# A change to a kernel

A Trainium2 kernel in raw Bass. Each change is traced through the code before it is run; then its result is given, and at the end why.

## The inputs

The reference program's inputs, by name, type and shape:

~~~text
x: float32 [4, 512, 512]
ctx_1024: float32 [4, 512, 256]
fside_BxSx2_0: float32 [4, 512, 2]
L0_attn_Wq: float32 [512, 512]
L0_attn_Wk: float32 [512, 512]
L0_attn_Wv: float32 [512, 512]
L0_attn_Wbeta: float32 [16, 512]
L0_attn_Wg1: float32 [32, 512]
L0_attn_Wg2: float32 [512, 32]
L0_attn_g_norm: float32 [512]
L0_attn_Wo: float32 [512, 512]
L0_xattn_in_proj_w: float32 [512, 256]
L0_xattn_conv_w: float32 [512, 1, 4]
L0_xattn_conv_b: float32 [512]
L0_xattn_x_proj_w: float32 [48, 512]
L0_xattn_dt_proj_w: float32 [512, 16]
L0_xattn_dt_proj_b: float32 [512]
L0_xattn_A_log: float32 [512, 16]
L0_xattn_D: float32 [512]
L0_ffn_up_weight: float32 [2048, 512]
L0_ffn_down_weight: float32 [512, 2048]
L0_ffn_up_scale: float32 [2048]
L0_ffn_down_scale: float32 [512]
L0_ffn_output_scale: float32 [1]
L1_attn_w_qkv: float32 [512, 1536]
L1_attn_b_qkv: float32 [1536]
L1_attn_pool_q: float32 [4, 512]
L1_attn_w_lm_qkv: float32 [512, 1536]
L1_attn_b_lm_qkv: float32 [1536]
L1_attn_w_lm_out: float32 [512, 512]
L1_attn_b_lm_out: float32 [512]
L1_attn_w_l2t_q: float32 [512, 512]
L1_attn_b_l2t_q: float32 [512]
L1_attn_w_l2t_out: float32 [512, 512]
L1_attn_b_l2t_out: float32 [512]
L1_attn_w_lm_kv: float32 [512, 1024]
L1_attn_b_lm_kv: float32 [1024]
L1_attn_w_out: float32 [512, 512]
L1_attn_b_out: float32 [512]
L1_attn_w_gate: float32 [512, 32]
L1_attn_b_gate: float32 [32]
L1_xattn_Wq: float32 [512, 512]
L1_xattn_Wkv: float32 [256, 1024]
L1_xattn_Wout: float32 [512, 512]
L1_xattn_bout: float32 [512]
L1_ffn_w1: float32 [1408, 512]
L1_ffn_w2: float32 [1408, 512]
L1_ffn_w3: float32 [512, 1408]
~~~

## The kernel

This version passes the check below. Parts that the changes do not touch are left out, as marked.

~~~python
from contextlib import ExitStack
import numpy as np
import concourse.bass as bass
from concourse import mybir
F32 = mybir.dt.float32
BF16 = mybir.dt.bfloat16
F32R = mybir.dt.float32r
ALU = mybir.AluOpType
ACT = mybir.ActivationFunctionType
AX = mybir.AxisListType
P = 128
B, L, D = 4, 512, 512
T = L // P
C = D // P
# ... lines 15 to 46 left out
    def at(self, name, k=None):
        per = self.s.per.get(name, 1)
        k = per if k is None else k
        return self.s[name], self.b * per + (self.s.base(name) + k)
# ... lines 51 to 57 left out
    def up(self, name, by=1):
        sem = self.s[name]
        self.s.risen[name] += by
        self.s.total[name] = self.s.total.get(name, 0) + by * (1 if isinstance(self.b, int) else B)
        if self.name == "pool" and by == 16:
            self.s.by_pool_dma.add(name)
        return sem, by
# ... lines 65 to 71 left out
class Ring:
    def __init__(self, stage, ps, first, count, plan, width=1):
        self.stage, self.ps, self.first, self.count, self.width = stage, ps, first, count, width
# ... lines 75 to 80 left out
    def bank(self, name):
        at = self.first + self.index[name] % self.count * self.width
        return self.ps[:, at, :] if self.width == 1 else self.ps[:, at:at + self.width, :]
    def at_free(self, pe, name):
# ... lines 85 to 87 left out
        else:
            last = max(j for j in range(len(self.by)) if j % self.count == i)
            eng, k = self.by[last][0], 0
        return pe.at(f"{self.stage}_emptied_by_{eng}", k)
    def at_filled(self, eng, name):
        return eng.at(f"{self.stage}_filled", self.index[name] + 1)
    def at_emptied(self, eng, name):
        by, k = self.by[self.index[name]]
        return eng.at(f"{self.stage}_emptied_by_{by}", k)
# ... lines 97 to 102 left out
    def empty(self, eng, name):
        rise = eng.up(f"{self.stage}_emptied_by_{eng.name}")
        assert (eng.name, eng.s.risen[f"{self.stage}_emptied_by_{eng.name}"]) == self.by[self.index[name]], name
        return rise
class Arena:
    def __init__(self, tensor, start=0, place=None):
        self.t, self.at, self.place = tensor, start, place
# ... lines 110 to 129 left out
        self.at = at
def spread(ap, axis, n):
    a = ap.unsqueeze(axis)
    shape = list(a.shape)
    shape[axis] = n
    return a.broadcast_to(shape)
# ... lines 136 to 141 left out
        ps = ring.bank(("xT", t))
# ... lines 143 to 148 left out
        ps = ring.bank((name, t))
        act.e.activation(
            dst[:, :, t * P:(t + 1) * P], ps.rearrange("p (c n) -> p c n", c=C), ACT.Copy).then_inc(*ring.empty(act, (name, t)))
def pe_project(pe, ring, name, lhsT, rhs, chunks, n=BANK, first=None):
    pe.e.wait_ge(*ring.at_free(pe, name))
    ps = ring.bank(name)
# ... lines 155 to 162 left out
    ps = ring.bank(name)
# ... lines 164 to 232 left out
        for at in reads:
# ... lines 234 to 246 left out
class Delta(Stage):
# ... lines 248 to 253 left out
    G, E = 4, 2
    Q, NQ = 32, 4
    PAIRS = B * 2
    N = T * 8
    STEPS = T * NQ
    def __init__(self, io, carve, ps, x_in, x_out):
        s = self
        s.io, s.x_in, s.x_out, s.ps = io, x_in, x_out, ps
        W = s.E * P
        s.wq, s.wk, s.wv, s.xT = (carve(C, D) for _ in range(4))
# ... lines 264 to 270 left out
        s.m_strict, s.m_causal = carve(s.Q), carve(s.Q)
        s.id32 = carve(s.Q, s.Q)
        s.ogT = carve(C, L)
        s.g1 = carve(L)
        s.beta = carve(T, s.H)
        s.K = carve(2, T, W)
        s.ss, s.oss = carve(T, 8), carve(T, 8)
        s.KT, s.KZ = carve(s.E, L), carve(s.E, s.G, L)
        s.QT = carve(2, s.E, L)
        s.mb, s.A = carve(s.N, s.Q), carve(s.N, s.Q)
        s.PT = carve(2, s.N, s.Q)
        s.sq, s.osq = (v.rearrange("p (t h) j -> p t (h j)", t=T) for v in (s.A, s.mb))
        s.p32, s.t32, s.prod = carve(s.Q, s.Q), carve(s.Q, s.Q), carve(s.Q * s.Q // 4)
        s.DT = carve(s.N, P)
        s.bk, s.bv, s.xv = carve(T, W), carve(T, W), carve(T, W)
        s.WT = carve(s.E, L)
# ... lines 287 to 291 left out
        s.ring = Ring("delta", ps, 0, 6, list(s.plan()))
        s.ws, s.sum = ps[:, 6, :], ps[:, 7, :W]
# ... lines 294 to 331 stand in the diff
        sp.e.dma_start(s.x[:, 0], s.x_in[0].rearrange("(t p) d -> p t d", p=P)).then_inc(*sp.up("delta_x", 16))
        load_weight(sp, w, s.wk, io["A_WkT"])
        load_weight(sp, w, s.wb, io["A_WbT"])
        load_weight(sp, w, s.wg1, io["A_Wg1T"])
        for dst, src in ((s.wg2[:s.HD, :], "A_Wg2T"), (s.gn, "A_gn"), (s.bm, "c_block32"), (s.gm, "c_group32"),
                         (s.m_strict, "c_strict32"), (s.m_causal, "c_causal32"), (s.id32, "c_id32")):
# ... lines 338 to 340 left out
    def sp_all(self, sp):
        s = self
        for p in range(-1, s.PAIRS + 1):
            n = p + 1
            if n < s.PAIRS:
# ... lines 346 to 359 left out
    def pieces(self, n):
        return range(5 * (n - 1), min(5 * n, self.PIECES)) if n else range(0)
# ... lines 362 to 373 left out
    def act_piece(self, act, k):
        s = self
        act.e.wait_ge(*act.on("delta_raw", 0, 16 * (k + 1)))
        if k:
            act.e.wait_ge(*act.on("delta_signs_stored", 0, 16 * k))
        act.e.activation(s.sg, s.raw, ACT.Sign).then_inc(*act.up("delta_signed"))
# ... lines 380 to 385 left out
    def sp_cut(self, sp, n):
# ... lines 387 to 389 left out
        sp.e.wait_ge(*s.ring.at_emptied(sp, ("A", n, 1)))
        for q in range(s.NQ):
            r = slice(s.Q * q, s.Q * q + s.Q)
            sp.e.dma_start(s.io["d_a"][q].rearrange("n i j -> i n j"), s.A[r]).then_inc(*sp.up("delta_cut", 16))
# ... lines 394 to 397 left out
    def sp_inverse(self, sp, n):
        s = self
        if n:
            sp.e.wait_ge(*sp.on("delta_dt", n - 1))
            sp.e.wait_ge(*s.ring.at_filled(sp, ("XV", n - 1, 1)))
# ... lines 403 to 421 left out
    def pool_all(self, pool):
        s, e = self, pool.e
        for n in range(1, s.PAIRS):
# ... lines 425 to 427 left out
            for j in range(s.Q - 1):
# ... lines 429 to 431 left out
                e.tensor_tensor(pr, spread(s.t32[:, :a, j], 2, m), spread(s.p32[:, a:, j], 1, a), ALU.mult).then_inc(*pool.up_step("delta"))
                pool.e.wait_ge(*pool.at_step("delta"))
                ins = e.tensor_tensor(s.t32[:, :a, a:], s.t32[:, :a, a:], pr, ALU.subtract)
                if j < s.Q - 2:
# ... lines 436 to 438 left out
        s.next.pool_front(pool, s.ring, s.ring.at_filled(pool, ("PT", s.PAIRS - 1, s.E - 1)))
    def pe_before(self, pe):
        pe.e.wait_ge(*pe.at_all("delta_weights"))
    def pe_all(self, pe):
        s = self
# ... lines 444 to 469 stand in the diff
        pe.e.wait_ge(*pe.on("delta_x", b))
        for t in range(T):
            pe.e.wait_ge(*R.at_free(pe, ("xT", b, t)))
            ps = R.bank(("xT", b, t))
# ... lines 474 to 479 stand in the diff
        for t in range(T):
# ... lines 481 to 496 stand in the diff
        s, e, R = self, pe.e, self.ring
        pe.e.wait_ge(*pe.on("delta_dt", p))
        pe.e.wait_ge(*pe.on("delta_bk", p))
        for c in range(s.E):
            pe.e.wait_ge(*R.at_free(pe, ("WT", p, c)))
            ps = R.bank(("WT", p, c))
            for t in range(T):
                for g in range(s.G):
                    at = c * s.G + g
                    ins = e.matmul(ps[g * s.HD:(g + 1) * s.HD, t * P:(t + 1) * P], s.bk[:, t, at * s.HD:(at + 1) * s.HD],
                                   s.DT[:, t * 8 + at, :], start=True, stop=True)
            ins.then_inc(*R.fill(pe, ("WT", p, c)))
        pe.e.wait_ge(*R.at_emptied(pe, ("V", p, 1)))
        for h in range(2):
            pe.e.wait_ge(*R.at_free(pe, ("XV", p, h)))
            ps = R.bank(("XV", p, h)).rearrange("p (t w) -> p t w", t=2)
            for t in range(2):
                for at in range(8):
                    w = slice(at * s.HD, (at + 1) * s.HD)
                    for q in range(s.NQ):
                        r = slice(q * s.Q, (q + 1) * s.Q)
                        ins = e.matmul(ps[r, t, w], s.DT[r, (2 * h + t) * 8 + at, r], s.bv[r, 2 * h + t, w], start=True, stop=True)
            ins.then_inc(*R.fill(pe, ("XV", p, h)))
    def pe_og(self, pe, p):
        s, R = self, self.ring
        pe.e.wait_ge(*pe.on("delta_og", p))
        for c in range(s.E):
# ... lines 524 to 527 left out
            ins.then_inc(*R.fill(pe, ("OT", p, c)))
    def pe_out(self, pe, b):
        s, R = self, self.ring
# ... lines 531 to 537 stand in the diff
            pe.e.wait_ge(*R.at_free(pe, ("KT", n, c)))
            ps = R.bank(("KT", n, c))
# ... lines 540 to 551 stand in the diff
            at = t * P + q * s.Q
            ins = pe.e.matmul(ps[q * s.Q:(q + 1) * s.Q, t * P:(t + 1) * P].rearrange("p (g j) -> p g j", g=s.G),
                              s.KT[:, c, at:at + s.Q], s.KZ[:, c, :, at:at + s.Q], start=True, stop=True)
# ... lines 555 to 560 stand in the diff
            for t in range(2):
                for k in range(C):
# ... lines 563 to 565 left out
            ins.then_inc(*R.fill(pe, ("V", n, h)))
            yield
        for c in range(s.E):
            pe.e.wait_ge(*R.at_free(pe, ("Q", n, c)))
            ps = R.bank(("Q", n, c))
            at = cols.start + c * P
            for k in range(C):
                ins = e.matmul(ps, s.wq[:, k, at:at + P], s.xT[:, k, :], start=(k == 0), stop=(k == C - 1))
                if k < C - 1:
# ... lines 575 to 588 stand in the diff
            pe.e.wait_ge(*pe.on("delta_q_split", n, (c + 1) * s.G))
            pe.e.wait_ge(*R.at_free(pe, ("PT", n, c)))
            for t in range(T):
                ins = s.pe_blocks(pe, R.bank(("PT", n, c)), c, t)
                if t == 1:
# ... lines 594 to 599 stand in the diff
            t, q = divmod(i, s.NQ)
            rows = slice(q * s.Q, (q + 1) * s.Q)
            if i == 0:
                pe.e.wait_ge(*R.at_emptied(pe, ("WT", p, 1)))
            else:
                pe.e.wait_ge(*pe.on("delta_s", p, i))
                for c in range(s.E):
                    at = (t % 2 * s.E + c) * P
                    ins = e.matmul(s.ws[rows, at:at + P], s.WT[:, c, i * s.Q:(i + 1) * s.Q], s.S[:, i, c * P:(c + 1) * P], start=True, stop=True)
                ins.then_inc(*pe.up("delta_ws"))
            if t and q == 0:
                s.pe_o(pe, p, t - 1)
# ... lines 612 to 621 left out
    def pe_o(self, pe, p, t):
        s, e, R = self, pe.e, self.ring
        name = ("o", p, t // 2)
        if t % 2 == 0:
            pe.e.wait_ge(*R.at_free(pe, name))
            if t == 0:
                pe.e.wait_ge(*R.at_emptied(pe, ("Q", p, 1)))
                pe.e.wait_ge(*R.at_emptied(pe, ("PT", p, 1)))
                pe.e.wait_ge(*pe.at_all("delta_zeros"))
        pe.e.wait_ge(*pe.on("delta_dl", p, (t + 1) * s.NQ))
        ps = R.bank(name).rearrange("p (t w) -> p t w", t=2)[:, t % 2]
        for c in range(s.E):
            for q in range(s.NQ):
                i = t * s.NQ + q
                e.matmul(ps[q * s.Q:(q + 1) * s.Q, c * P:(c + 1) * P], s.QT[:, p % 2, c, i * s.Q:(i + 1) * s.Q], s.S[:, i, c * P:(c + 1) * P],
                         start=(t % 2 == 0 and c == 0), stop=False, skip_group_check=True)
        for at in range(8):
            w = slice(at * s.HD, (at + 1) * s.HD)
            for q in range(s.NQ):
                ins = e.matmul(ps[q * s.Q:(q + 1) * s.Q, w], s.PT[:, p % 2, t * 8 + at, :], s.dl[:, t % 2, q, w],
                               start=False, stop=True, skip_group_check=True)
        if t % 2 == 0:
            ins.then_inc(*pe.up("delta_o"))
        else:
            ins.then_inc(*R.fill(pe, name))
    def act_before(self, act):
        act.e.wait_ge(*act.at_all("delta_weights"))
    def act_all(self, act):
        s = self
# ... lines 651 to 694 stand in the diff
        e.activation(s.g1[:s.HD, :], R.bank(("g1", b))[:s.HD, :], ACT.Copy).then_inc(*R.empty(act, ("g1", b)))
    def act_k(self, act, n):
        s, e, R = self, act.e, self.ring
        if n >= 2:
            act.e.wait_ge(*act.on("delta_upd", n - 2))
        for h in range(2):
            act.e.wait_ge(*R.at_filled(act, ("K", n, h)))
            e.activation(s.K[:, n % 2, 2 * h:2 * h + 2].rearrange("p t w -> p (t w)"), R.bank(("K", n, h)), ACT.Silu).then_inc(*R.empty(act, ("K", n, h)))
        act.e.wait_ge(*R.at_emptied(act, ("K", n, 1)))
        if n:
            act.e.wait_ge(*act.on("delta_cut", n - 1))
        e.activation(s.sq, s.K[:, n % 2], ACT.Square).then_inc(*act.up("delta_sq"))
    def act_triangles(self, act, p):
        s, e, R = self, act.e, self.ring
        if p:
            act.e.wait_ge(*act.on("delta_dl", p - 1))
        for c in range(s.E):
            act.e.wait_ge(*R.at_filled(act, ("WT", p, c)))
            e.activation(s.WT[:, c, :], R.bank(("WT", p, c)), ACT.Copy).then_inc(*R.empty(act, ("WT", p, c)))
        for h in range(2):
            act.e.wait_ge(*R.at_filled(act, ("XV", p, h)))
            e.activation(s.xv[:, 2 * h:2 * h + 2].rearrange("p t w -> p (t w)"), R.bank(("XV", p, h)), ACT.Copy).then_inc(*R.empty(act, ("XV", p, h)))
    def act_og(self, act, p):
        s, R = self, self.ring
        if p % 2 == 0 and p:
            act.e.wait_ge(*R.at_filled(act, ("y", p // 2 - 1, T - 1)))
        for c in range(s.E):
            at = p % 2 * s.E + c
            act.e.wait_ge(*R.at_filled(act, ("OT", p, c)))
            act.e.mul(s.ogT[:, at, :], R.bank(("OT", p, c)), s.gn[:, at:at + 1]).then_inc(*R.empty(act, ("OT", p, c)))
    def act_split_k(self, act, n):
        s, e, R = self, act.e, self.ring
        if n:
            act.e.wait_ge(*R.at_filled(act, ("PT", n - 1, 1)))
        for c in range(s.E):
            act.e.wait_ge(*R.at_filled(act, ("KT", n, c)))
            ps = R.bank(("KT", n, c))
# ... lines 732 to 747 stand in the diff
            for g in range(s.G):
                e.mul(s.KZ[:, c, g, :], s.QT[:, n % 2, c, :], s.gm[:, g:g + 1]).then_inc(*act.up("delta_q_split"))
            for k in pieces[2 + c:3 + c]:
                s.act_piece(act, k)
        if n >= 2:
            act.e.wait_ge(*R.at_emptied(act, ("o", n - 2, 1)))
        for h in range(2):
            act.e.wait_ge(*R.at_filled(act, ("G", n, h)))
            e.activation(s.gate[:, n % 2, 2 * h:2 * h + 2].rearrange("p t w -> p (t w)"), R.bank(("G", n, h)), ACT.Sigmoid).then_inc(*R.empty(act, ("G", n, h)))
        for k in pieces[4:]:
            s.act_piece(act, k)
    def act_og_square(self, act, p):
# ... lines 760 to 762 left out
        if p + 1 < s.PAIRS:
            act.e.wait_ge(*s.ring.at_emptied(act, ("A", p + 1, 1)))
# ... lines 765 to 768 left out
    def dve_inverse(self, dve):
# ... lines 770 to 772 left out
        for j in range(s.Q - 1):
# ... lines 774 to 776 left out
            e.tensor_tensor(pr, spread(s.t32[:, :a, j], 2, m), spread(s.p32[:, a:, j], 1, a), ALU.mult).then_inc(*dve.up_step(st))
            dve.e.wait_ge(*dve.at_step(st))
            ins = e.tensor_tensor(s.t32[:, :a, a:], s.t32[:, :a, a:], pr, ALU.subtract)
            if j < s.Q - 2:
# ... lines 781 to 783 left out
    def dve_all(self, dve):
        s = self
        for p in range(-1, s.PAIRS + 1):
            n = p + 1
            front, back = n < s.PAIRS, 0 <= p < s.PAIRS
# ... lines 789 to 796 stand in the diff
            if p == s.PAIRS - 1:
# ... lines 798 to 807 stand in the diff
                dve.b = 0
            for i in range(s.STEPS):
                if back:
                    s.dve_step(dve, p, i)
# ... lines 812 to 823 stand in the diff
                s.dve_gated(dve, p, 1)
    def dve_beta(self, dve, b):
        s = self
        dve.e.wait_ge(*s.ring.at_emptied(dve, ("beta", b)))
        dve.e.tensor_scalar(s.beta, s.beta, 2.0, None, ALU.mult).then_inc(*dve.up("delta_beta"))
        dve.e.wait_ge(*dve.on("delta_beta", b))
    def heads(self, n):
# ... lines 831 to 842 stand in the diff
        e.reciprocal(s.ss, s.ss).then_inc(*dve.up_step(st))
# ... lines 844 to 859 stand in the diff
            dve.e.wait_ge(*s.ring.at_filled(dve, ("WT", n - 1, 1)))
        dve.e.wait_ge(*dve.on("delta_k_unit", n))
        w = lambda v: v.rearrange("p t (h d) -> p t h d", d=s.HD)
        dve.e.tensor_tensor(w(s.bk), w(s.K[:, n % 2]), spread(s.beta[:, :, s.heads(n)], 3, s.HD), ALU.mult).then_inc(*dve.up("delta_bk"))
    def dve_beta_v(self, dve, n, h):
        s, R = self, self.ring
        if n:
            dve.e.wait_ge(*R.at_filled(dve, ("XV", n - 1, 1)))
        dve.e.wait_ge(*R.at_filled(dve, ("V", n, h)))
        w = lambda v: v.rearrange("p t (h d) -> p t h d", d=s.HD)
        ps = R.bank(("V", n, h)).rearrange("p (t w) -> p t w", t=2)
        dve.e.tensor_tensor(w(s.bv[:, 2 * h:2 * h + 2]), w(ps), spread(s.beta[:, 2 * h:2 * h + 2, s.heads(n)], 3, s.HD), ALU.mult).then_inc(*R.empty(dve, ("V", n, h)))
    def dve_causal(self, dve, n, c):
        s, R = self, self.ring
# ... lines 874 to 876 left out
        ps = R.bank(("PT", n, c)).rearrange("p (t h j) -> p t h j", t=T, h=s.G)
        out = s.PT[:, n % 2].rearrange("p (t h) j -> p t h j", t=T)[:, :, c * s.G:(c + 1) * s.G, :]
        dve.e.tensor_tensor(out, ps, spread(spread(s.m_causal, 1, s.G), 1, T), ALU.mult).then_inc(*R.empty(dve, ("PT", n, c)))
    def dve_step(self, dve, p, i):
        s, e, R = self, dve.e, self.ring
        t, q = divmod(i, s.NQ)
        rows = slice(q * s.Q, (q + 1) * s.Q)
        W = s.E * P
        if i == 0:
            dve.e.wait_ge(*dve.at_all("delta_zeros"))
            dve.e.wait_ge(*R.at_emptied(dve, ("XV", p, 1)))
# ... lines 888 to 897 left out
        if i < s.STEPS - 1:
# ... lines 899 to 901 left out
            e.tensor_tensor(s.S[:, i + 1, :].rearrange("p (c v) -> p c v", c=s.E), s.sum.rearrange("p (c v) -> p c v", c=s.E),
                            spread(s.bm, 1, s.E), ALU.mult).then_inc(*dve.up("delta_s"))
    def dve_gated(self, dve, p, h):
        s, R = self, self.ring
# ... lines 906 to 911 left out
        ps = R.bank(("o", p, h)).rearrange("p (t w) -> p t w", t=2)
# ... lines 913 to 920 left out
    def dve_og_scale(self, dve, p):
# ... lines 922 to 926 left out
        e.tensor_tensor(og, og, spread(s.oss, 3, s.HD), ALU.mult).then_inc(*dve.up("delta_og"))
    def dve_residual(self, dve, b):
        s, R = self, self.ring
# ... lines 930 to 938 left out
class Scan(Stage):
# ... lines 940 to 942 left out
    N, R, K = 16, 16, 4
    CC = 2
    W = 2
    G = 8
# ... lines 947 to 961 left out
        s.io, s.x_in, s.x_out, s.ps = io, x_in, x_out, ps
        s.pad, s.early_from = s.K - 1, carve.at
        s.wi, s.ctx, s.wk = carve(s.CC, D), carve(s.CC, s.pad + L), carve(s.K, s.CC, len(s.PE_CONV) * P)
        s.up = carve(len(s.POOL_CONV), s.pad + L)
        s.taps = carve(s.K, L)
        s.dead = (s.early_from, carve.at)
        s.wx, s.cw, s.cb, s.dtb, s.A, s.Dp = carve(C, s.R + 2 * s.N), carve(C, s.K), carve(C), carve(C), carve(C, s.N), carve(C)
# ... lines 969 to 976 left out
        s.dt, s.xd, s.wdt = carve(2, C, L), carve(L), carve(D)
# ... lines 978 to 1002 left out
    def sp_early(self, sp):
        s, io, w = self, self.io, "scan_weights"
        load_weight(sp, w, s.wi, io["B_inT"])
        for k in range(s.CC):
            sp.e.dma_start(s.wk[:, :, k], io["B_convR"].partition_broadcast(P).rearrange("p (k n) -> p k n", k=s.K)).then_inc(*sp.up(w, 16))
# ... lines 1008 to 1016 left out
    def sp_front(self, sp, ring):
        s = self
        sp.e.wait_ge(*ring.at_emptied(sp, ("xd",)))
        sp.e.dma_start(s.io["d_bc"][0].rearrange("a n l -> (a n) l"), s.xd[s.R:s.R + 2 * s.N, :]).then_inc(*sp.up("scan_bc_kept", 16))
# ... lines 1021 to 1036 left out
    def pe_front(self, pe, ring):
# ... lines 1038 to 1040 left out
        for c in range(C):
# ... lines 1042 to 1046 left out
            for tap in taps:
                for k in range(s.CC):
# ... lines 1049 to 1053 left out
                    last = tap in (None, s.K - 1) and k == s.CC - 1
# ... lines 1055 to 1059 left out
        pe.e.wait_ge(*ring.at_free(pe, ("xd",)))
        m = s.R + 2 * s.N
        for c in range(C):
            pe.e.wait_ge(*pe.on("scan_u", 0, c + 1))
            ins = e.matmul(ring.bank(("xd",))[:m], s.wx[:, c, :], s.u[:, 0, c, :], start=(c == 0), stop=(c == C - 1))
            if c == C - 1:
                ins.then_inc(*ring.fill(pe, ("xd",)))
            yield
    def act_front(self, act, ring):
# ... lines 1069 to 1080 left out
        act.e.wait_ge(*ring.at_filled(act, ("xd",)))
        act.e.activation(s.xd[:m, :], ring.bank(("xd",))[:m, :], ACT.Copy).then_inc(*ring.empty(act, ("xd",)))
# ... lines 1083 to 1094 left out
    def act_before(self, act):
        act.e.wait_ge(*act.at_all("scan_weights"))
        act.e.activation(self.A, self.A, ACT.Exp).then_inc(*act.up("scan_exp_a"))
    def dve_before(self, dve):
# ... lines 1099 to 1101 left out
        dve.e.tensor_scalar(s.A, s.A, -1.0, None, ALU.mult).then_inc(*dve.up("scan_a"))
# ... lines 1103 to 1128 left out
        bank = s.in_bank(c)
# ... lines 1130 to 1159 left out
    def pool_add_tap(self, pool, b, c, k):
# ... lines 1161 to 1163 left out
        last = k == s.K - 1
# ... lines 1165 to 1191 left out
    def act_xd(self, act, b):
# ... lines 1193 to 1197 left out
        act.e.activation(s.xd[:m, :], s.ps[:m, s.FRONT, :], ACT.Copy).then_inc(*act.up("scan_xd"))
    def sp_keep_bc(self, sp, b):
# ... lines 1200 to 1202 left out
        sp.e.dma_start(s.io["d_bc"][b].rearrange("a n l -> (a n) l"), s.xd[s.R:s.R + 2 * s.N, :]).then_inc(*sp.up("scan_bc_kept", 16))
# ... lines 1204 to 1216 left out
    def pe_dt(self, pe, b, c):
# ... lines 1218 to 1221 left out
        pe.e.wait_ge(*(pe.on("scan_xd", b - 1) if b else s.before.at_emptied(pe, ("xd",))))
# ... lines 1223 to 1225 left out
        pe.e.matmul(s.soft_bank(b, c), s.wdt[:32, c * P:(c + 1) * P], s.xd[:32, :], start=True, stop=True).then_inc(*pe.up("scan_raw"))
# ... lines 1227 to 1272 left out
    def dve_drive(self, dve, b, c, g):
# ... lines 1274 to 1283 left out
        dve.e.tensor_tensor(s.h[:, i % s.HS].rearrange("p (w l) -> p w l", w=s.W), spread(s.ps[:, s.DTU, :], 1, s.W), s.bc[turn % s.SLOTS][:, 0], ALU.mult).then_inc(*dve.up("scan_driven"))
    def act_decay(self, act, b, c, g):
# ... lines 1286 to 1295 left out
        for w in range(s.W):
            n = g * s.W + w
            act.e.activation(s.dA[:, i % 2, w, 1:], s.dt[:, b % 2, c, 1:], ACT.Exp, scale=s.A[:, c, n:n + 1]).then_inc(*act.up("scan_decay"))
# ... lines 1299 to 1313 left out
    def pe_sum(self, pe, b, c, g):
# ... lines 1315 to 1325 left out
        for w in range(s.W):
            last = g == s.G - 1 and w == s.W - 1
# ... lines 1328 to 1360 left out
        bank = s.ps[:, s.TAIL if b < B - 1 else t, :]
# ... lines 1362 to 1540 left out
        s.up = [first[:, 0], first[:, 1], second[:, 0], second[:, 1]]
# ... lines 1542 to 1548 left out
        s.ring = Ring("sign", ps, 0, 8, list(s.plan()))
# ... lines 1550 to 1613 left out
        s, R = self, self.ring
# ... lines 1615 to 1622 left out
        s, e, R = self, pe.e, self.ring
# ... lines 1624 to 1628 left out
        ps = R.bank(("up", b, m))
# ... lines 1630 to 1634 left out
        s, e, R = self, pe.e, self.ring
        pe.e.wait_ge(*R.at_free(pe, ("y", b, t)))
        ps = R.bank(("y", b, t))
# ... lines 1638 to 1644 left out
        s, R = self, self.ring
# ... lines 1646 to 1650 left out
        s, R = self, self.ring
# ... lines 1652 to 1668 left out
        s, e, R = self, act.e, self.ring
# ... lines 1670 to 1697 left out
        s, R = self, self.ring
# ... lines 1699 to 1702 left out
        ps = R.bank(("xT", b, t)).rearrange("p (c n) -> p c n", c=C)
# ... lines 1704 to 1706 left out
        e.tensor_tensor(low, ps, high.bitcast(F32), ALU.subtract).then_inc(*R.empty(dve, ("xT", b, t)))
    def dve_h(self, dve, b, m):
        s, R = self, self.ring
# ... lines 1710 to 1713 left out
        s, e, R = self, dve.e, self.ring
# ... lines 1715 to 1732 left out
        s, e, R = self, dve.e, self.ring
# ... lines 1734 to 1748 left out
        s, e, R = self, dve.e, self.ring
# ... lines 1750 to 1776 left out
class Landmark(Stage):
# ... lines 1778 to 1783 left out
    N, NG = C * T, 2 * T
# ... lines 1785 to 1817 left out
        s.xT, s.raw, s.sw, s.m1 = carve(C, L), carve(2, L), carve(2, L), carve(L)
# ... lines 1819 to 1823 left out
        s.v, s.QT, s.KT = carve(2, T, D), carve(2, C, L), carve(2, C, L)
# ... lines 1825 to 1839 left out
        s.ring = Ring("landmark", ps, 0, 7, [e for step in s.steps for e in s.entries(*step)])
# ... lines 1841 to 1851 left out
        for k, front in enumerate(s.FIRST_FRONT):
# ... lines 1853 to 1883 left out
        elif chain in ("pool_v", "read_v", "ls"):
            yield from (((chain, b, i), "dve") for i in range(2))
        elif chain and chain not in ("pool_w", "read_w"):
# ... lines 1887 to 1968 left out
        for n, (phase, b, k, chain, front) in enumerate(s.steps):
# ... lines 1970 to 2000 left out
    def pool_scale(self, pool, b, i):
# ... lines 2002 to 2004 left out
        pool.e.tensor_tensor(p, p, spread(s.ls[:, i % 3], 2, s.S), ALU.mult).then_inc(*pool.up("landmark_scaled"))
# ... lines 2006 to 2037 left out
        for phase, b, k, chain, front in s.steps:
# ... lines 2039 to 2059 left out
        s, e, R = self, pe.e, self.ring
# ... lines 2061 to 2084 left out
        ps = R.bank(name)
# ... lines 2086 to 2096 left out
        s, e, R = self, pe.e, self.ring
# ... lines 2098 to 2100 left out
        ps = R.bank(rows)
# ... lines 2102 to 2106 left out
        s, e, R = self, pe.e, self.ring
# ... lines 2108 to 2111 left out
        s, e, R = self, pe.e, self.ring
# ... lines 2113 to 2125 left out
    def pe_landmarks(self, pe, step, b):
        s, e, R = self, pe.e, self.ring
# ... lines 2128 to 2130 left out
        KT = s.KT[:, b % 2]
# ... lines 2132 to 2139 left out
        elif step in ("pool_T", "read_T"):
# ... lines 2141 to 2145 left out
        elif step in ("pool_v", "read_v"):
            s.pe_pool_values(pe, step, b)
            return
        elif step in s.SMALL:
# ... lines 2150 to 2160 left out
        elif step in ("lv", "gv"):
# ... lines 2162 to 2205 left out
        s, e, R = self, pe.e, self.ring
# ... lines 2207 to 2213 left out
        ps = R.bank(("s", b, i)).rearrange("p (h k) -> p h k", h=s.HC)
# ... lines 2215 to 2220 left out
        s, R = self, self.ring
        pe.e.wait_ge(*R.at_free(pe, name))
        ps = R.bank(name)
# ... lines 2224 to 2235 left out
        ps = s.ro.bank(name)
# ... lines 2237 to 2246 left out
        s, e, R = self, pe.e, self.ring
# ... lines 2248 to 2274 left out
        s, e, R = self, pe.e, self.ring
        for phase, b, k, chain, front in s.steps:
# ... lines 2277 to 2302 left out
        s, e, R = self, act.e, self.ring
# ... lines 2304 to 2321 left out
        s, e, R = self, act.e, self.ring
# ... lines 2323 to 2326 left out
        elif step in ("pool_T", "read_T"):
# ... lines 2328 to 2358 left out
        s, R = self, self.ring
# ... lines 2360 to 2373 left out
        s, e, R = self, act.e, self.ring
# ... lines 2375 to 2395 left out
        for phase, b, k, chain, front in s.steps:
# ... lines 2397 to 2427 left out
        s, e, R, st = self, dve.e, self.ring, "landmark"
# ... lines 2429 to 2458 left out
        s, e, R, st, w = self, dve.e, self.ring, "landmark", step[:4]
# ... lines 2460 to 2471 left out
        s, e, R, st = self, dve.e, self.ring, "landmark"
# ... lines 2473 to 2486 left out
        s, R = self, self.ring
# ... lines 2488 to 2491 left out
        s, e, R, st = self, dve.e, self.ring, "landmark"
# ... lines 2493 to 2498 left out
        s, e, R = self, dve.e, self.ring
        name = (step, b)
        dve.e.wait_ge(*R.at_filled(dve, name))
        ps = R.bank(name)[:, :C * s.NL].rearrange("p (c n) -> p c n", c=C)
        if step in ("lk", "gk"):
            s.dve_landmark_k(dve, name, ps, s.blk if step == "lk" else s.bgk)
        elif step in ("lq", "l2q"):
# ... lines 2506 to 2522 left out
        s, e, R, st = self, dve.e, self.ring, "landmark"
# ... lines 2524 to 2527 left out
        elif step in ("pool_T", "read_T"):
# ... lines 2529 to 2534 left out
        elif step in s.SMALL:
            s.dve_rows(dve, step, b)
        elif step in ("lv", "gv"):
# ... lines 2538 to 2570 left out
        s, e, R = self, dve.e, self.ring
# ... lines 2572 to 2597 left out
        s, e, R, st = self, dve.e, self.ring, "landmark"
# ... lines 2599 to 2629 left out
        s, e, R = self, dve.e, self.ring
# ... lines 2631 to 2648 left out
        for phase, b, k, chain, front in s.steps:
# ... lines 2650 to 2669 left out
class Cross(Stage):
    name, pool_works, unrolled, PLACED = "cross", True, True, True
    H, DH = 32, 16
    CC = 2
    Q_PARTS = (0, 0, 1)
    K_PARTS = (0, 1, 0)
    N = 3 * 16
    UNITS, HU = 4 * B, 8
    G = 4
    KEYS = L // P
    STEPS = HU * T
    PAIRS = STEPS // 2
# ... lines 2682 to 2692 left out
        s.io, s.x_in, s.x_out, s.ps = io, x_in, x_out, ps
        s.V, s.E = carve(s.SLOTS, T, s.HU, s.VW), carve(2, s.G, L)
# ... lines 2695 to 2704 left out
        s.wo, s.half_pi, s.xT = carve(C, D), carve(1), carve(C, L)
# ... lines 2706 to 2758 left out
    def pieces(self, step):
        return [(name, k, len(steps)) for name, steps in self.misc for k, at in enumerate(steps) if at == step]
# ... lines 2761 to 3012 left out
    def pe_all(self, pe):
        s = self
        for i in s.iterations():
            for step in range(s.PAIRS):
# ... lines 3017 to 3023 left out
                if step % 2 == 0:
                    g, k, _ = s.head((2 * step - 4) % s.STEPS)
# ... lines 3026 to 3083 left out
    def act_av(self, act, u, g):
        s = self
        act.e.wait_ge(*s.rav.at_filled(act, (u, g)))
        last = (u, 0) if g else (u - 1, 1)
# ... lines 3088 to 3410 left out
def build(nc, io, per):
    with ExitStack() as ctx:
# ... lines 3413 to 3432 left out
        def _(e):
# ... lines 3434 to 3444 left out
        def _(e):
# ... lines 3446 to 3455 left out
        def _(e):
# ... lines 3457 to 3466 left out
        def _(e):
# ... lines 3468 to 3477 left out
        def _(e):
# ... lines 3479 to 3580 left out
~~~

## The check

Each version is built for the chip and then run in the instruction-level simulator with its race detector on. The run must end, and the outputs must be finite and agree with the reference within bounds. A version can fail by a data race, a semaphore race, a deadlock, NaN or inf, wrong values, a read of memory that it has not written, or a refusal by the build. The simulator fills memory that was never written with NaN and refuses most reads of bytes that still belong to an earlier tile. The race detector takes semaphore waits and drains, with what follows from them, as order. Queue order serves between TensorE's matmuls and transposes, except in the row-tile case below; on another engine it does not order a compute instruction's write after an earlier compute instruction's read, whatever the distance. It also counts as data races, when nothing orders them, two engines on one PSUM bank and 32-partition quadrant, reads included; two matmuls from different row tiles of one tiling mode into one bank and quadrant; and two Pool instructions in which different Q7 cores both read or both write the same 16 partitions, the cores being counted from each operand's start partition. A wait on an engine's compute instruction covers its earlier compute instructions. Most reads of SBUF or PSUM bytes last written under another tensor's name are refused, padding included.

## Change 1, to the kernel above

~~~diff
--- before.py
+++ after.py
@@ -294,38 +294,54 @@
     def turns(self, name):
         return 1 if name in self.ONCE + self.RING else B if name in self.TURNS else self.PAIRS
     def plan(self):
+        yield from ((("xT", 0, t), "act") for t in range(T))
+        yield from ((("K", 0, h), "act") for h in range(2))
+        yield ("beta", 0), "act"
         for p in range(-1, self.PAIRS + 1):
             n = p + 1
-            front, back = n < self.PAIRS, 0 <= p < self.PAIRS
-            if front and n % 2 == 0:
-                yield from ((("xT", n // 2, t), "act") for t in range(T))
-                yield from (((name, n // 2), "act") for name in ("beta", "g1"))
+            front, back, even = n < self.PAIRS, 0 <= p < self.PAIRS, p % 2 == 0
+            triangles = [((name, p, i), "act") for name in ("WT", "XV") for i in range(2)]
+            if back and not even:
+                yield from triangles
             if front:
-                yield from ((("K", n, h), "act") for h in range(2))
-            if back:
-                yield from (((name, p, i), "act") for name in ("WT", "XV") for i in range(2))
+                yield from ((("KT", n, e), "act") for e in range(2))
             if p >= 1:
                 yield from ((("OT", p - 1, e), "act") for e in range(2))
-                if p % 2 == 0:
+                if even:
                     yield from ((("y", p // 2 - 1, t), "dve") for t in range(T))
+            if p == -1:
+                yield ("g1", 0), "act"
             if front:
-                yield from ((("KT", n, e), "act") for e in range(2))
                 yield from ((("A", n, e), "dve") for e in range(2))
+            if back and even:
+                yield from triangles
+            if p == self.PAIRS - 1:
+                yield from ((("in", c), "act") for c in range(2))
+                yield ("o", p, 0), "dve"
+                yield from ((("in", c), "act") for c in range(2, C))
+                yield ("xd",), "act"
+                yield ("o", p, 1), "dve"
+            elif front:
+                tokens = even and n + 1 < self.PAIRS
                 yield from ((("V", n, h), "dve") for h in range(2))
-                yield from ((("Q", n, e), "act") for e in range(2))
-            last = p == self.PAIRS - 1
-            if last:
-                yield from ((("in", c), "act") for c in range(2))
-            if back:
-                yield ("o", p, 0), "dve"
-            if front:
+                yield ("Q", n, 0), "act"
+                if back and not even:
+                    yield ("o", p, 0), "dve"
+                yield ("Q", n, 1), "act"
+                if back and even:
+                    yield ("o", p, 0), "dve"
+                if tokens:
+                    yield from ((("xT", (n + 1) // 2, t), "act") for t in range(T))
                 yield from ((("G", n, h), "act") for h in range(2))
                 yield from ((("PT", n, e), "dve") for e in range(2))
-            if last:
-                yield from ((("in", c), "act") for c in range(2, C))
-                yield ("xd",), "act"
-            if back:
-                yield ("o", p, 1), "dve"
+                if n + 1 < self.PAIRS:
+                    yield ("K", n + 1, 0), "act"
+                if back:
+                    yield ("o", p, 1), "dve"
+                if n + 1 < self.PAIRS:
+                    yield ("K", n + 1, 1), "act"
+                if tokens:
+                    yield from (((name, (n + 1) // 2), "act") for name in ("beta", "g1"))
     def sp_before(self, sp):
         s, io, w = self, self.io, "delta_weights"
         sp.e.dma_start(s.ident, io["c_masks"][:, 0, :]).then_inc(*sp.up(w, 16))
@@ -444,26 +460,39 @@
         for p in range(-1, s.PAIRS + 1):
             n = p + 1
             front, back = n < s.PAIRS, 0 <= p < s.PAIRS
+            if p == -1:
+                for _ in s.pe_tokens(pe, 0):
+                    pass
+                for _ in s.pe_k(pe, 0):
+                    pass
+                s.pe_beta(pe, 0)
+            if back and p % 2:
+                s.pe_triangles(pe, p)
             if front:
-                if n % 2 == 0:
-                    s.pe_tokens(pe, n // 2)
-                s.pe_k(pe, n)
-            if back:
-                s.pe_triangles(pe, p)
+                s.pe_keys(pe, n)
             if p >= 1:
                 s.pe_og(pe, p - 1)
                 if p % 2 == 0:
                     s.pe_out(pe, p // 2 - 1)
-            if front:
-                s.pe_gram(pe, n)
             if p == -1:
+                s.pe_g1(pe, 0)
+            if front and p % 2 == 0:
+                for _ in s.pe_gram(pe, n):
+                    pass
+            if back and p % 2 == 0:
+                s.pe_triangles(pe, p)
+            if p == -1:
+                for _ in s.pe_gram(pe, n):
+                    pass
                 pe.e.wait_ge(*pe.at_all("delta_late"))
             fill = s.pe_fill(pe, n) if front else s.next.pe_front(pe, s.ring) if p < s.PAIRS else iter(())
             if back:
                 s.pe_chain(pe, p, fill)
+                if front:
+                    s.pe_o(pe, p, T - 1)
             for _ in fill:
                 pass
-            if back:
+            if back and not front:
                 s.pe_o(pe, p, T - 1)
     def pe_tokens(self, pe, b):
         s, e, R = self, pe.e, self.ring
@@ -474,6 +503,10 @@
             for c in range(C):
                 ins = e.transpose(ps[:, c * P:(c + 1) * P], s.x[:, b % 2, t, c * P:(c + 1) * P], s.ident)
             ins.then_inc(*R.fill(pe, ("xT", b, t)))
+            if t % 2:
+                yield
+    def pe_beta(self, pe, b):
+        s, e, R = self, pe.e, self.ring
         pe.e.wait_ge(*R.at_emptied(pe, ("xT", b, T - 1)))
         pe.e.wait_ge(*R.at_free(pe, ("beta", b)))
         ps = R.bank(("beta", b))
@@ -481,16 +514,22 @@
             for k in range(C):
                 ins = e.matmul(ps[:, t * s.H:(t + 1) * s.H], s.xT[:, k, t * P:(t + 1) * P], s.wb[:, k, :], start=(k == 0), stop=(k == C - 1))
         ins.then_inc(*R.fill(pe, ("beta", b)))
+    def pe_g1(self, pe, b):
+        s, R = self, self.ring
         pe_project(pe, R, ("g1", b), lambda k: s.wg1[:, k, :], lambda k: s.xT[:, k, :], C)
     def pe_k(self, pe, n):
         s, R, cols = self, self.ring, self.columns(n)
+        pe.e.wait_ge(*R.at_emptied(pe, ("xT", n // 2, T - 1)))
         for h in range(2):
             pe.e.wait_ge(*R.at_free(pe, ("K", n, h)))
             ps = R.bank(("K", n, h)).rearrange("p (t w) -> p t w", t=2)
             for t in range(2):
                 for k in range(C):
                     ins = pe.e.matmul(ps[:, t], s.xT[:, k, (2 * h + t) * P:(2 * h + t + 1) * P], s.wk[:, k, cols], start=(k == 0), stop=(k == C - 1))
+                    if k == 1 or (k == C - 1 and t == 0):
+                        yield
             ins.then_inc(*R.fill(pe, ("K", n, h)))
+            yield
     def columns(self, n):
         return slice(n % 2 * self.E * P, (n % 2 + 1) * self.E * P)
     def pe_triangles(self, pe, p):
@@ -531,7 +570,7 @@
         pe.e.wait_ge(*R.at_emptied(pe, ("OT", 2 * b + 1, 1)))
         for t in range(T):
             pe_project(pe, R, ("y", b, t), lambda k: s.ogT[:, k, t * P:(t + 1) * P], lambda k: s.wo[:, k, :], C)
-    def pe_gram(self, pe, n):
+    def pe_keys(self, pe, n):
         s, e, R = self, pe.e, self.ring
         pe.e.wait_ge(*pe.on("delta_k_unit", n))
         for c in range(s.E):
@@ -540,12 +579,17 @@
             for t in range(T):
                 ins = e.transpose(ps[:, t * P:(t + 1) * P], s.K[:, n % 2, t, c * P:(c + 1) * P], s.ident)
             ins.then_inc(*R.fill(pe, ("KT", n, c)))
+    def pe_gram(self, pe, n):
+        s, R = self, self.ring
         for c in range(s.E):
             pe.e.wait_ge(*R.at_emptied(pe, ("KT", n, c)))
             pe.e.wait_ge(*R.at_free(pe, ("A", n, c)))
             for t in range(T):
                 ins = s.pe_blocks(pe, R.bank(("A", n, c)), c, t)
+                if t == 1:
+                    yield
             ins.then_inc(*R.fill(pe, ("A", n, c)))
+            yield
     def pe_blocks(self, pe, ps, c, t):
         s = self
         for q in range(s.NQ):
@@ -555,6 +599,9 @@
         return ins
     def pe_fill(self, pe, n):
         s, e, R, cols = self, pe.e, self.ring, self.columns(n)
+        tokens = n % 2 and n + 1 < s.PAIRS
+        if n and n % 2 == 0:
+            yield from s.pe_gram(pe, n)
         for h in range(2):
             pe.e.wait_ge(*R.at_free(pe, ("V", n, h)))
             ps = R.bank(("V", n, h)).rearrange("p (t w) -> p t w", t=2)
@@ -575,14 +622,14 @@
                     yield
             ins.then_inc(*R.fill(pe, ("Q", n, c)))
             yield
+        if tokens:
+            yield from s.pe_tokens(pe, (n + 1) // 2)
         pe.e.wait_ge(*R.at_emptied(pe, ("g1", n // 2)))
         for h in range(2):
             pe.e.wait_ge(*R.at_free(pe, ("G", n, h)))
             ps = R.bank(("G", n, h)).rearrange("p (t w) -> p t w", t=2)
             for t in range(2):
                 ins = e.matmul(ps[:, t], s.g1[:s.HD, (2 * h + t) * P:(2 * h + t + 1) * P], s.wg2[:s.HD, cols], start=True, stop=True)
-                if t == 0:
-                    yield
             ins.then_inc(*R.fill(pe, ("G", n, h)))
             yield
         for c in range(s.E):
@@ -594,6 +641,11 @@
                     yield
             ins.then_inc(*R.fill(pe, ("PT", n, c)))
             yield
+        if n + 1 < s.PAIRS:
+            yield from s.pe_k(pe, n + 1)
+        if tokens:
+            s.pe_beta(pe, (n + 1) // 2)
+            s.pe_g1(pe, (n + 1) // 2)
     def pe_chain(self, pe, p, fill):
         s, e, R = self, pe.e, self.ring
         for i in range(s.STEPS):
@@ -651,44 +703,58 @@
         for p in range(-1, s.PAIRS + 1):
             n = p + 1
             front, back = n < s.PAIRS, 0 <= p < s.PAIRS
-            if front:
-                if n % 2 == 0:
-                    s.act_tokens(act, n // 2)
-                s.act_k(act, n)
+            tokens = p % 2 == 0 and n + 1 < s.PAIRS
+            if p == -1:
+                s.act_tokens(act, 0)
+                s.act_k(act, 0)
             if p >= 1:
                 act.e.wait_ge(*act.on("delta_og_squares", p - 1))
                 act.e.activation(s.oss, s.oss, ACT.Sqrt).then_inc(*act.up("delta_og_root"))
             if front:
                 act.e.wait_ge(*act.on("delta_k_squares", n))
                 act.e.activation(s.ss, s.ss, ACT.Sqrt).then_inc(*act.up("delta_k_root"))
-            if back:
+                if n % 2 == 0:
+                    s.act_beta(act, n // 2)
+                    if n:
+                        s.act_g1(act, n // 2)
+            if back and p % 2:
                 s.act_triangles(act, p)
+            if front:
+                s.act_split_k(act, n)
             if p >= 1:
                 s.act_og(act, p - 1)
+            if p == -1:
+                s.act_g1(act, 0)
             if p == s.PAIRS - 1:
                 s.next.act_front(act, s.ring)
-            if front:
-                s.act_split_k(act, n)
             if p >= 1 and p % 2 == 0:
                 act.b = p // 2 - 1
                 s.norm.act_sqrt(act)
                 act.b = 0
+            if back and p % 2 == 0:
+                s.act_triangles(act, p)
             if front:
-                s.act_fill(act, n)
+                s.act_fill(act, n, tokens)
             if back:
                 s.act_og_square(act, p)
+            if n + 1 < s.PAIRS:
+                s.act_k(act, n + 1)
     def act_tokens(self, act, b):
         s, e, R = self, act.e, self.ring
         if b:
-            act.e.wait_ge(*R.at_filled(act, ("V", 2 * b - 1, 1)))
+            act.e.wait_ge(*R.at_filled(act, ("Q", 2 * b - 1, 1)))
         for t in range(T):
             act.e.wait_ge(*R.at_filled(act, ("xT", b, t)))
             e.activation(s.xT[:, :, t * P:(t + 1) * P], R.bank(("xT", b, t)).rearrange("p (c n) -> p c n", c=C), ACT.Copy).then_inc(*R.empty(act, ("xT", b, t)))
+    def act_beta(self, act, b):
+        s, e, R = self, act.e, self.ring
         act.e.wait_ge(*R.at_filled(act, ("beta", b)))
         if b:
             act.e.wait_ge(*act.on("delta_bk", 2 * b - 1))
             act.e.wait_ge(*R.at_emptied(act, ("V", 2 * b - 1, 1)))
         e.activation(s.beta.rearrange("p t h -> p (t h)"), R.bank(("beta", b))[:, :T * s.H], ACT.Sigmoid).then_inc(*R.empty(act, ("beta", b)))
+    def act_g1(self, act, b):
+        s, e, R = self, act.e, self.ring
         act.e.wait_ge(*R.at_filled(act, ("g1", b)))
         if b:
             act.e.wait_ge(*R.at_filled(act, ("G", 2 * b - 1, 1)))
@@ -732,16 +798,20 @@
             for g in range(s.G):
                 e.mul(s.KZ[:, c, g, :], ps, s.gm[:, g:g + 1]).then_inc(*act.up("delta_k_split"))
             e.activation(s.KT[:, c, :], ps, ACT.Copy).then_inc(*R.empty(act, ("KT", n, c)))
-    def act_fill(self, act, n):
+    def act_fill(self, act, n, tokens):
         s, e, R = self, act.e, self.ring
+        pieces = s.pieces(n)
         if n >= 2:
             act.e.wait_ge(*R.at_filled(act, ("o", n - 2, 1)))
+        for k in pieces[:1]:
+            s.act_piece(act, k)
         for c in range(s.E):
             act.e.wait_ge(*R.at_filled(act, ("Q", n, c)))
             e.activation(s.QT[:, n % 2, c, :], R.bank(("Q", n, c)), ACT.Silu).then_inc(*R.empty(act, ("Q", n, c)))
-        pieces = s.pieces(n)
-        for k in pieces[:2]:
+        for k in pieces[1:2]:
             s.act_piece(act, k)
+        if tokens:
+            s.act_tokens(act, (n + 1) // 2)
         act.e.wait_ge(*R.at_filled(act, ("A", n, 1)))
         for c in range(s.E):
             act.e.wait_ge(*R.at_emptied(act, ("Q", n, c)))
@@ -789,8 +859,6 @@
             if p >= 1:
                 s.dve_og_squares(dve, p - 1)
             if front:
-                if n % 2 == 0:
-                    s.dve_beta(dve, n // 2)
                 s.dve_k_squares(dve, n)
             if p >= 1:
                 s.dve_og_scale(dve, p - 1)
@@ -798,10 +866,14 @@
                 s.next.dve_front(dve)
             if front:
                 s.dve_k_unit(dve, n)
+                if n % 2 == 0:
+                    s.dve_beta(dve, n // 2)
+                s.dve_mask(dve, n)
             if p >= 1 and p % 2 == 0:
                 s.dve_residual(dve, p // 2 - 1)
-            if front:
-                s.dve_gram(dve, n)
+            if front and p % 2 == 0:
+                s.dve_gram(dve, n, 0)
+                s.dve_gram(dve, n, 1)
             if p >= 1 and p % 2 == 0:
                 dve.b = p // 2 - 1
                 s.norm.dve_scale(dve, s.x[:, dve.b % 2], s.x[:, dve.b % 2])
@@ -812,12 +884,14 @@
                 if back and i == 10:
                     s.dve_gated(dve, p, 0)
                 if front:
-                    if i == 1:
+                    if p % 2 and i in (1, 2):
+                        s.dve_gram(dve, n, i - 1)
+                    if i == 3:
                         s.dve_beta_k(dve, n)
                         if n == 0:
                             s.dve_inverse(dve)
-                    if i in (3, 5):
-                        s.dve_beta_v(dve, n, (i - 3) // 2)
+                    if i in (4, 6):
+                        s.dve_beta_v(dve, n, (i - 4) // 2)
                     if i in (12, 13):
                         s.dve_causal(dve, n, i - 12)
             if back:
@@ -831,12 +905,14 @@
         return slice(n % 2 * 8, n % 2 * 8 + 8)
     def dve_k_squares(self, dve, n):
         s, e, st = self, dve.e, "delta"
-        e.tensor_tensor(s.mb.rearrange("p (t h) j -> p t h j", t=T), spread(s.beta[:, :, s.heads(n)], 3, s.Q),
-                        spread(spread(s.m_strict, 1, 8), 1, T), ALU.mult).then_inc(*dve.up("delta_mb"))
         dve.e.wait_ge(*dve.on("delta_sq", n))
         e.tensor_reduce(s.ss, s.sq.rearrange("p t (h d) -> p t h d", d=s.HD), AX.X, ALU.add).then_inc(*dve.up_step(st))
         dve.e.wait_ge(*dve.at_step(st))
         e.tensor_scalar(s.ss, s.ss, 1e-6, None, ALU.add).then_inc(*dve.up("delta_k_squares"))
+    def dve_mask(self, dve, n):
+        s = self
+        dve.e.tensor_tensor(s.mb.rearrange("p (t h) j -> p t h j", t=T), spread(s.beta[:, :, s.heads(n)], 3, s.Q),
+                            spread(spread(s.m_strict, 1, 8), 1, T), ALU.mult).then_inc(*dve.up("delta_mb"))
     def dve_k_unit(self, dve, n):
         s, e, st = self, dve.e, "delta"
         dve.e.wait_ge(*dve.on("delta_k_root", n))
@@ -844,16 +920,15 @@
         dve.e.wait_ge(*dve.at_step(st))
         k = s.K[:, n % 2].rearrange("p t (h d) -> p t h d", d=s.HD)
         e.tensor_tensor(k, k, spread(s.ss, 3, s.HD), ALU.mult).then_inc(*dve.up("delta_k_unit"))
-    def dve_gram(self, dve, n):
+    def dve_gram(self, dve, n, c):
         s, R = self, self.ring
         if n:
             dve.e.wait_ge(*dve.on("delta_cut", n - 1))
         dve.e.wait_ge(*dve.on("delta_mb", n))
         at = lambda v, c: v.rearrange("p (t h) j -> p t h j", t=T)[:, :, c * s.G:(c + 1) * s.G, :]
-        for c in range(s.E):
-            dve.e.wait_ge(*R.at_filled(dve, ("A", n, c)))
-            ps = R.bank(("A", n, c)).rearrange("p (t h j) -> p t h j", t=T, h=s.G)
-            dve.e.tensor_tensor(at(s.A, c), ps, at(s.mb, c), ALU.mult).then_inc(*R.empty(dve, ("A", n, c)))
+        dve.e.wait_ge(*R.at_filled(dve, ("A", n, c)))
+        ps = R.bank(("A", n, c)).rearrange("p (t h j) -> p t h j", t=T, h=s.G)
+        dve.e.tensor_tensor(at(s.A, c), ps, at(s.mb, c), ALU.mult).then_inc(*R.empty(dve, ("A", n, c)))
     def dve_beta_k(self, dve, n):
         s = self
         if n:
~~~

### Trace

1. Hunks in order.
 - `plan`: new order of the 6-bank ring entries; `K`, `xT`, `beta`, `g1` of the next pair move into the tail of pair p.
 - `pe_all`: triangles, keys, gram reordered by parity of p; `pe_o(T-1)` moves ahead of the fill remainder when front.
 - `pe_tokens`, `pe_k`, `pe_gram` become generators; `pe_beta`, `pe_g1`, `pe_keys` split out.
 - `pe_fill`: gram first for even n, then V, Q, xT (odd n), G with its inner yield removed, PT, K of n+1, beta, g1.
 - `act_all`, `act_tokens`, `act_beta`, `act_g1`, `act_fill`: evacuations follow the new order.
 - `dve_all`, `dve_mask`, `dve_gram(c)`: the beta mask comes later; gram runs before the loop for even p and at i = 1, 2 for odd p; `bk` at i = 3, `bv` at 4 and 6. `dve_gated(p, 0)` stays at `i == 10`.

2. ACT order against the plan. At p = -1 ACT empties xT, K(0), beta, KT(0), g1, Q, G, K(1), as planned. At p = 0: KT(1), WT, XV, Q, Q, xT(1), G, K(2). At p = 1: beta 1, g1 1, triangles(1), KT(2), OT(0). At p = 7: triangles, OT(6), `act_front`. All agree, so the assert in `empty` holds for ACT.

3. DVE order. p = 0: A(1), V(1), o(0,0), PT(1), o(0,1). p = 2: y before A, through `dve_residual` before `dve_gram`. p = -1: `-1 % 2` is 1 in Python, so gram runs at i = 1, 2, before V. The plan agrees.

4. Data in place. Is xT overwritten too early? `act_tokens` waits for `("Q", 2 * b - 1, 1)` filled; V and K of that batch precede it on PE, and a wait covers earlier instructions of that engine. Closed. Does `dve_mask` read beta before it is doubled? `dve_beta` ends with a wait on `delta_beta`, and it runs first. Closed. `sq` shares bytes with `A`: `act_k(n+1)` waits for `delta_cut` n before its Square. Closed. `beta` is overwritten only after `delta_bk` and V(2b-1,1) emptied. Closed.

5. x loads. `pe_tokens(b)` now runs one pair earlier and waits for `delta_x` b. The SP lines that load later batches are left out; they cannot be judged.

6. Ring banks at even p, first trip p = 0. From V the plan reads: V0, V1, Q0, Q1, o0, xT0, xT1, xT2, xT3, G0, G1, PT0, PT1, K0, o1, K1, beta, g1. The ring has six banks, so an entry reuses the bank of the entry six before it. xT0 follows XV1, xT1 follows V0, xT2 follows V1, xT3 follows Q0, G0 follows Q1, and G1 follows o0. So `pe_fill` reaches `pe.e.wait_ge(*R.at_free(pe, ("G", n, 1)))` and needs o(0,0) emptied by DVE.

7. When does DVE empty o(0,0)? In the loop `s.dve_step(dve, p, i)` comes first, then `if back and i == 10: s.dve_gated(dve, p, 0)`. DVE must therefore finish `dve_step` 10 first. Step 10 works from PE's `s.ws` of step 10, announced by `ins.then_inc(*pe.up("delta_ws"))` inside PE chain iteration 10. The lines of `dve_step` that take that wait are left out, but the recurrence needs the product.

8. In which chain iteration does PE issue G1? The lines that advance `fill` (after `pe_o`) are left out, so the rate must come from the plan. `at_filled` compares one counter with `index + 1`, so fills must occur in plan order. o0 is filled by `pe_o(p, 1)`, called at i = 8 (`if t and q == 0`, t = 2).
 - Q yields four times per c (three for `k < C - 1`, one after the fill). V, if spaced like the new `pe_k`, gives four per h.
 - Even p: V 8 and Q 8 must precede o0, and the next advance issues xT0, which must follow it. So iterations 0 to 7 make 16 advances.
 - Odd p: gram 4, V 8, Q0 4 precede o0: again 16. The rate is two per iteration.
 - Second half, odd p: Q1 4, G 2, PT 4, K0 4 = 14 must be done before o1, K1 not (four more). Even p: xT 2, G 2, PT 4, K0 4 = 12 done, K1's fourth advance not. So 14 or 15 advances in iterations 8 to 15, which fits two per iteration with one fewer at the end.

9. Count on at p = 0. Iteration 8: advance 17 issues xT0 and xT1, advance 18 issues xT2 and xT3. Iteration 9: advance 19 issues G0, advance 20 reaches G1. With the former inner yield in G removed, G1 comes directly after G0.

10. State then. PE waits in iteration 9 for o(0,0) emptied. o(0,0) is filled, at iteration 8, but DVE empties it only after `dve_step` 10. That step needs `delta_ws` 10, which sits on PE behind the wait. The instruction stream is one queue, and the waiting G1 is ahead of the ws matmul of iteration 10. Neither side moves.

11. Does the same close elsewhere? At p = 1, 3 and 5 the entry six after o0 is K0: after o0 come Q1, G0, G1, PT0, PT1, K0. Its first advance is number 27, iteration 13, after DVE has passed step 10. No cycle there. In the old plan the sixth entry after o0 was outside the chain's remaining fill, so `i == 10` was harmless. For p = 0, 2, 4 the new xT entries pull G1 onto the bank of o0.

12. Could a lower rate rescue it? It would need at most three advances in iterations 8 and 9 together while still reaching 14 by the end; only a skip at iteration 8 would do so. The unseen pacing lines leave that open, but the counts fit an even two per iteration. Operand legality and shapes are unchanged by the moves.

13. Weighing: order of fills and of evacuations agrees with the plan, and the moved data accesses keep their waits. The one cycle found is PE at G(1,1) on o(0,0) against DVE at step 10 on PE, first met at p = 0. The forecast is a deadlock, with the fill pacing as the remaining doubt.

Verdict before the run: it deadlocks (chance of passing: 36 in 100).

### Result

The version deadlocked.

~~~text
DeadlockException: Deadlock detected!
simulate(): machine quiescent with 25 timeline(s) still parked — deadlock:
  Core 0: PE waits for DVE, DVE waits for PE.
  Core 0: PE is stuck at I-16227 (Matmult, kernel.py:632): signal3 (Sem103) is 10 and must be >= 11. DVE I-9245 (TensorTensor, kernel.py:989) would add 1, but comes 3 instructions after I-9240, where DVE is stuck; 69 more instructions would add to it.
  Core 0: DVE is stuck at I-9240 (TensorTensor, kernel.py:972): signal38 (Sem206) is 9 and must be >= 10. PE I-16231 (Matmult, kernel.py:660) would add 1, but comes
~~~

## Trying a fix

Steps 6 to 10 found it. PE's matmul at 632 is G1 wanting the 11th DVE emptying, o(0,0), after A, V, PT of pair 0 and A, V of pair 1. DVE, at 972, wants the 10th `delta_ws`; nine exist, so PE stands in iteration 9. Emptying after step 9 breaks the cycle.

~~~diff
--- before.py
+++ after.py
@@ -882,5 +882,5 @@
                 if back:
                     s.dve_step(dve, p, i)
-                if back and i == 10:
+                if back and i == 9:
                     s.dve_gated(dve, p, 0)
                 if front:
~~~

Of `delta_ws`, step 9 needs only the ninth, already raised, and o(p,0) is filled in PE iteration 8, so DVE can empty it while PE waits at G1. The order of DVE's evacuations is unchanged: V at 4 and 6, o, then PT at 12 and 13. No space or count moves. The remaining risks are waits in the left-out lines of `dve_gated` and a later fault, perhaps a race over `xT`, `mb` or the x loads, that the early stop hid. Chance of passing: 82 in 100.

The patched version passed the check.

The run confirms that the cycle at G1 is gone and that nothing behind it fails the check; the patched version was not run on a chip. The patch cures the fault and keeps the whole change. DVE's `dve_gated(dve, p, 0)` now stands ahead of `dve_step` 10. By the printed lines `i == 8` would also serve, since PE fills o(p,0) in iteration 8 before that iteration's later fills; left-out lines of `dve_gated` may hold further waits.

## Why change 1 failed

In a six-bank ring an entry takes the bank of the entry six before it, and `R.at_free` makes PE wait for that one's emptying. So neither the emptying instruction nor any instruction ahead of it on its engine may need a product that PE issues behind the wait. Here `dve_step` 10, ahead of `dve_gated(dve, p, 0)` on DVE, needed one.

In the passing kernel before the change, the sixth entry after o(0,0) was xT0 of batch 1, which PE issued in the next trip of the `p` loop, after the whole chain, so `i == 10` was harmless. A chip would hang too: both waits are unsatisfiable by the code's own order, which the Trainium skill's hang page lists as a cause. Not run on a chip.

The trace in hindsight. The forecast was right. Steps 6 to 10 decided it, and they hold: the bank of o(0,0) reused by G1, then the pacing, then the two waits. One clause of step 12 is false: a skip at iteration 9 would also leave three advances in iterations 8 and 9, so a skip at iteration 8 was not the only way to that count.

Steps 8, 9 and 12 rested on the left-out pacing of `fill`, inferred as two advances per iteration; step 7 on the left-out wait of `dve_step`. The message settles both for this place: PE stops after ws 9 and before ws 10, and DVE waits for ws 10. The skip imagined in step 12 did not save it. The x loads of step 5 stay unjudged there; the patched version passed the check.

To carry over. When ring entries are inserted after one that another engine empties at a fixed loop step, recount which later entry inherits its bank. Check that the producer reaches that entry only after issuing whatever the emptying instruction, and every instruction ahead of it on its engine, waits for.
